# A change to a kernel

A Trainium2 kernel in raw Bass for eight cores. Each change is traced through the code before it is run; then its result is given, and at the end why.

## The inputs

From the reference program:

~~~python
kernel_name = 'mk_xattn_seq_d2_seqx_r8_3f70e7'
~~~

The reference program's inputs, by name, type and shape, before any split over the cores:

~~~text
x: float32 [32, 64, 256]
ctx_1024: float32 [32, 64, 128]
pos_1xS: int32 [1, 64]
mask_BxS_ik0: int32 [32, 64]
L0_xattn_W_mem: float32 [256, 128]
L0_xattn_W_gate: float32 [256, 512]
L0_xattn_b_gate: float32 [256]
L0_xattn_norm_w: float32 [256]
L1_xattn_ln_in_w: float32 [256]
L1_xattn_ln_post_attn_w: float32 [256]
L1_xattn_ln_post_cross_w: float32 [256]
L1_xattn_v_qkv: float32 [256, 768]
L1_xattn_l_qkv: float32 [256, 768]
L1_xattn_v_dense: float32 [256, 256]
L1_xattn_l_dense: float32 [256, 256]
L1_xattn_cq_w: float32 [256, 128]
L1_xattn_ckv_w: float32 [128, 256]
L1_xattn_cdense_w: float32 [128, 256]
L1_xattn_v_gate: float32 [256, 688]
L1_xattn_v_up: float32 [256, 688]
L1_xattn_v_down: float32 [688, 256]
L1_xattn_l_gate: float32 [256, 688]
L1_xattn_l_up: float32 [256, 688]
L1_xattn_l_down: float32 [688, 256]
~~~

## The kernel

This version passes the check below. Parts that the changes do not touch are left out, as marked.

~~~python
from contextlib import ExitStack
import concourse.bass as bass
from concourse import mybir
F32 = mybir.dt.float32
F32R = mybir.dt.float32r
I32 = mybir.dt.int32
ALU = mybir.AluOpType
ACT = mybir.ActivationFunctionType
AX_X = mybir.AxisListType.X
P = 128
B, S, D, C = 32, 64, 256, 128
CORES = 8
TOK = B * S // CORES
NT = TOK // P
KD = D // P
E = 2
HEADS = 16
HD, CHD = D // HEADS, C // HEADS
PAIRS = HEADS // 2
INNER = 688
FULL = INNER // P
LEFT = INNER - FULL * P
UNITS = FULL + 1
WIDE = 2 * P
PARTS = tuple(min(WIDE, INNER - at) for at in range(0, INNER, WIDE))
EPS = 1e-6
MASKED = -1e30
VB, CVB = 2 * HD + 2, 2 * CHD + 2
GU = 2 * INNER
QKV = 3 * D
STAGE = 8 * P
RING = 5
EPS_COL = D
AT_LN = P + S + 8
AT_TRIG = AT_LN + 3 * KD
AT_POS = AT_TRIG + 2 * HD
AT_MASK = AT_POS + S
FIXED = AT_MASK + 2 * NT
def build_program(nc, a, out):
    with ExitStack() as ctx:
        def sb(name, shape, dt=F32):
            return ctx.enter_context(nc.sbuf_tensor(name, shape, dt))
        def sem(name):
            return ctx.enter_context(nc.semaphore(name))
        def sems(name, n):
            return [sem(f"{name}{k}") for k in range(n)]
        qkv_hi, qkv_lo = sb("qkv_hi", [P, KD, E, QKV], F32R), sb("qkv_lo", [P, KD, E, QKV], F32R)
        gu_hi, gu_lo = sb("gu_hi", [P, KD * E * GU], F32R), sb("gu_lo", [P, KD * E * GU], F32R)
# ... lines 49 to 53 left out
        with (nc.sbuf_tensor("xw", [P, KD * C + KD * TOK], F32) as xw,
              nc.sbuf_tensor("cx", [P, TOK + 2 * C], F32) as cx,
              nc.sbuf_tensor("w_l0", [P, KD * D + 2 * D], F32) as w_l0,
              nc.sbuf_tensor("q0", [P, TOK], F32) as q0,
              nc.sbuf_tensor("p0", [P, 2, P], F32) as p0,
              nc.sbuf_tensor("am", [P, TOK], F32) as am,
              nc.sbuf_tensor("xn", [P, NT * D + D], F32) as xn):
            pass
        h = sb("h", [P, NT, INNER])
        h_hi, h_lo = sb("h_hi", [P, UNITS, TOK], F32R), sb("h_lo", [P, UNITS, TOK], F32R)
        t_hi, t_lo = sb("t_hi", [P, KD, E, TOK], F32R), sb("t_lo", [P, KD, E, TOK], F32R)
        f = sb("f", [P, NT, D + 1])
        res = sb("res", [P, NT, D + 1])
        sm = sb("sm", [P, NT, 2, 512])
        v_tok = sb("v_tok", [P, NT, D])
        q_t = sb("q_t", [P, NT, 2, P])
        kblk = sb("kblk", [P, NT, 2, 2, P])
        vblk = sb("vblk", [P, NT, 2, PAIRS, VB])
# ... lines 72 to 76 left out
        x2_t = sb("x2_t", [P, NT, KD, P])
        cq_t = sb("cq_t", [P, NT, P])
        cctx_n = sb("cctx_n", [P, NT, C])
        cctx_t = sb("cctx_t", [P, NT, P])
# ... lines 81 to 84 left out
        ln = fixed[:, AT_LN:AT_LN + 3 * KD].rearrange("p (n k) -> p n k", n=3)
        trig_tab = fixed[0:S, AT_TRIG:AT_TRIG + 2 * HD]
        pos_i = fixed[0:S, AT_POS:AT_POS + S].bitcast(I32)
        mask_in = fixed[:, AT_MASK:AT_MASK + 2 * NT].bitcast(I32).rearrange("p (n t) -> p n t", n=2)
        ident_r, causal_r = sb("ident_r", [P, P], F32R), sb("causal_r", [P, S], F32R)
        qkv_scale = sb("qkv_scale", [P, KD])
        b_row, ones_row = sb("b_row", [1, D]), sb("ones_row", [1, P])
        mask_is1, pick, pick_half = sb("mask_is1", [P, 2, NT]), sb("pick", [P, E, NT]), sb("pick_half", [P, E, NT])
        pos_f, pos_neg = sb("pos_f", [S, S]), sb("pos_neg", [S, S])
        onehot = sb("onehot", [S, 2, S])
        trig, trig_s = sb("trig", [P, 2, HD]), sb("trig_s", [P, NT, 2, HD])
        top0, sum0 = sb("top0", [P, NT]), sb("sum0", [P, 2, NT])
        top = sb("top", [P, NT, 2, 8])
        inv = sb("inv", [P, NT, PAIRS, 2])
        mean_sq, rms = sb("mean_sq", [P, 4, NT]), sb("rms", [P, 4, NT])
        both, minus_half = sb("both", [P, NT]), sb("minus_half", [P, 1])
        idle = sb("idle", [P, 2 * P], F32R)
        ps = ctx.enter_context(nc.psum_tensor("ps", [P, 8, 512], F32))
# ... lines 103 to 110 left out
        w_cdense, ln_mlp = w_late[:, at_cdense:at_cdense + D], w_late[:, at_cdense + D:]
        def SC(t, c):
            return 4 * t + c
        def G(t):
            return 4 * t + 2
        def H(t):
            return 4 * t + 3
        def part_bank(t, j):
            return (SC(t, 0), SC(t, 1), G(t))[j]
        def turned_bank(t, j):
            return (H(t), SC(t, 0), SC(t, 1))[j]
        SC0, P0T, GM, TRIG, Q0 = SC(0, 0), SC(0, 1), SC(1, 0), SC(1, 1), H(1)
        CK, CV = SC(0, 0), SC(0, 1)
        def tile(t):
            return slice(t * P, (t + 1) * P)
        def inner(n):
            return slice(0, P if n < FULL else LEFT)
        def blocks_of(j):
            return range(2 * j, 2 * j + (2 if j < len(PARTS) - 1 else UNITS - 2 * j))
        def gu_part(w, j, k, e):
            width = 2 * PARTS[j]
            at = KD * E * 2 * WIDE * j + (k * E + e) * width
            return w[:, at:at + width]
        chunks = [(a["w_qkv"][k, e], P, QKV, qkv_hi[:, k, e], qkv_lo[:, k, e]) for k in range(KD) for e in range(E)]
        DENSE_CHUNK = len(chunks)
        chunks += [(a["w_dense"], P, KD * E * D, dense_hi[:, :, :].rearrange("p k n -> p (k n)"),
                    dense_lo[:, :, :].rearrange("p k n -> p (k n)"))]
        GU_CHUNK = len(chunks)
# ... lines 139 to 143 left out
        DOWN_CHUNK = len(chunks)
# ... lines 145 to 149 left out
        def turn(n):
            return n // RING + 1
        def h_part(t, j):
            return h[:, t, j * WIDE:j * WIDE + PARTS[j]]
        def part_count(t, j):
            return t * len(PARTS) + j + 1
        def turned_parts(t, j):
            bank = ps[:, turned_bank(t, j), 0:2 * P].rearrange("p (n c) -> p n c", c=P)
            n = 2 * j
            if j < len(PARTS) - 1:
                return [(h_hi[:, n:n + 2, tile(t)], h_lo[:, n:n + 2, tile(t)], bank)]
            return [(h_hi[:, n, tile(t)], h_lo[:, n, tile(t)], bank[:, 0]),
                    (h_hi[0:LEFT, n + 1, tile(t)], h_lo[0:LEFT, n + 1, tile(t)], bank[0:LEFT, 1])]
        def down_chunk(n):
            return DOWN_CHUNK + (n // 2 if n < FULL else (FULL + 1) // 2)
        xw_in, cx_in, gxf_in, gate_m_in, b_in, xn_in, late_in = (
            sem(n) for n in "xw_in cx_in gxf_in gate_m_in b_in xn_in late_in".split())
        stored = sem("stored")
        raw_in, w_hi_r, w_lo_r = (sems(n, RING) for n in "raw_in w_hi_r w_lo_r".split())
        zeroed, filled, scale_r, cq_w_r = sem("zeroed"), sem("filled"), sem("scale_r"), sem("cq_w_r")
        pos_done, trig_mm, trig_r, gm_mm, gm_r = (sem(n) for n in "pos_done trig_mm trig_r gm_mm gm_r".split())
        mask_set, is1, pick_v, picks, half_r, diag_r = (
            sem(n) for n in "mask_set is1 pick_v picks half_r diag_r".split())
        ck_mm, ck_r, cv_r = sem("ck_mm"), sem("ck_r"), sem("cv_r")
        idle_set = sem("idle_set")
        q0_mm, q0_r, sc0_mm, top0_r, low0_r, exp0_r, sum0_r, inv0_r, p0_r = (
            sem(n) for n in "q0_mm q0_r sc0_mm top0_r low0_r exp0_r sum0_r inv0_r p0_r".split())
        p0t_mm, p0t_r, am_mm, am_r, mcz_mm, tanh_r, gated, fused, g_r = (
            sem(n) for n in "p0t_mm p0t_r am_mm am_r mcz_mm tanh_r gated fused g_r".split())
        sq_r, vsum_r, rms_r, x1_r = sems("sq_r", 4), sem("vsum_r"), sems("rms_r", 4), sem("x1_r")
        ft_mm, ft_hi, ft_lo, qk_mm, v_mm, v_r, vb_r = (
            sem(n) for n in "ft_mm ft_hi ft_lo qk_mm v_mm v_r vb_r".split())
        trigs_r, rope_parts, q_rope, k_rope, qt_mm, kt_mm, qt_r, kb_r = (
            sem(n) for n in "trigs_r rope_parts q_rope k_rope qt_mm kt_mm qt_r kb_r".split())
        strip_mm = sems("strip_mm", 2)
        s_mm, top_r, low_r, exp_r, pt_mm, pt_r = (sems(n, 2) for n in "s_mm top_r low_r exp_r pt_mm pt_r".split())
        pv_mm, inv_r, ctx_r = sems("pv_mm", 2), sems("inv_r", 2), sems("ctx_r", 2)
        ctxt_mm, ctx_hi_r, ctx_lo_r, dense_mm, x2_v, x2_r = (
            sem(n) for n in "ctxt_mm ctx_hi_r ctx_lo_r dense_mm x2_v x2_r".split())
        x2t_mm, x2t_r, cq_mm, cq_r = sem("x2t_mm"), sem("x2t_r"), sem("cq_mm"), sem("cq_r")
        cctxt_mm, cctxt_r, cd_mm, x3_r = sem("cctxt_mm"), sem("cctxt_r"), sem("cd_mm"), sem("x3_r")
        mi_r, mi_hi_r, mi_lo_r, mit_hi_mm, mit_lo_mm, mit_hi_r, mit_lo_r = (
            sem(n) for n in "mi_r mi_hi_r mi_lo_r mit_hi_mm mit_lo_mm mit_hi_r mit_lo_r".split())
        gu_mm, ht_mm, th_r, tg_r, h_r, h_hi_r, h_lo_r, down_mm, y_v, y_r = (
            sem(n) for n in "gu_mm ht_mm th_r tg_r h_r h_hi_r h_lo_r down_mm y_v y_r".split())
        def f32(ap):
            return ap.bitcast(F32)
        block = ctx.enter_context(nc.Block())
        @block.sync
        def _(sp):
            def load_chunk(n):
                src, rows, cols = chunks[n][:3]
                if n >= RING:
                    sp.wait_ge(w_lo_r[n % RING], turn(n - RING))
                sp.dma_start(stage[0:rows, n % RING, 0:cols], src).then_inc(raw_in[n % RING], 16)
            sp.dma_start(xw[:, :], a["xw"]).then_inc(xw_in, 16)
            sp.dma_start(cx[:, :], a["cx"]).then_inc(cx_in, 16)
            sp.dma_start(gxf[:, :], a["gxf"]).then_inc(gxf_in, 16)
            sp.dma_start(w_l0[:, 0:KD * D + D], a["w_gate_m"]).then_inc(gate_m_in, 16)
            sp.dma_start(b_row[:, :], a["b_gate"]).then_inc(b_in, 16)
            load_chunk(0)
            load_chunk(1)
# ... lines 212 to 222 left out
        def _(act):
            def copy(out_, in_, scale=1.0):
                return act.activation(out_, in_, ACT.Copy, scale=scale)
            def split_chunk(n):
                _, rows, cols, hi, _ = chunks[n]
                act.wait_ge(raw_in[n % RING], 16 * turn(n))
                copy(hi, stage[0:rows, n % RING, 0:cols]).then_inc(w_hi_r[n % RING], 1)
            def squares(n, t):
                return (sm[:, t, 0, :], sm[:, t, 1, :], kblk[:, t].rearrange("p m e n -> p (m e n)"),
                        vblk[:, t].rearrange("p b h c -> p (b h c)"))[n]
            def mean_square(n, t, x, width):
                act.activation(squares(n, t)[:, 0:width], x[:, t, 0:width],
                               ACT.Square, scale=float(D) ** -0.5,
                               accum_out=mean_sq[:, n, t:t + 1]).then_inc(sq_r[n], 1)
            def ck_blocks():
                act.wait_ge(ck_mm, 1)
                for m in range(4):
                    last = copy(ckblk[:, m, :], ps[:, CK, 0:TOK], consts[:, 2 + m:3 + m])
                last.then_inc(ck_r, 1)
            def q0_out():
                act.wait_ge(q0_mm, 1)
                copy(q0[:, :], ps[:, Q0, 0:TOK], float(D) ** -0.5).then_inc(q0_r, 1)
            def exp0():
                act.wait_ge(low0_r, 1)
                act.activation(p0[:, 0, :], p0[:, 0, :], ACT.Exp).then_inc(exp0_r, 1)
            def gm_out():
                act.wait_ge(gm_mm, 1)
                copy(w_ctx[:, D:2 * D], ps[:, GM, 0:D]).then_inc(gm_r, 1)
            def p0_t_out():
                act.wait_ge(p0t_mm, 1)
                copy(p0[:, 1, :], ps[:, P0T, 0:P]).then_inc(p0t_r, 1)
            def am_out(t):
                act.wait_ge(am_mm, t + 1)
                copy(am[:, tile(t)], ps[:, H(t), 0:P]).then_inc(am_r, 1)
            def trig_out():
                act.wait_ge(trig_mm, 1)
                copy(trig[:, :, :], ps[:, TRIG, 0:2 * HD]).then_inc(trig_r, 1)
            def mask_tables():
                act.wait_ge(gxf_in, 16)
                copy(ident_r[:, :], ident)
                copy(causal_r[:, :], causal).then_inc(mask_set, 1)
            def diagonals(t):
                act.wait_ge(picks, 1)
                for e in range(E):
                    last = copy(diag[:, t, e, :], ident, pick[:, e, t:t + 1])
                last.then_inc(diag_r, 1)
            def gate(t):
                act.wait_ge(mcz_mm, t + 1)
                act.activation(f[:, t, 0:D], ps[:, G(t), D:2 * D], ACT.Tanh, scale=0.5).then_inc(tanh_r, 1)
            def squares_f(t):
                act.wait_ge(fused, t + 1)
                mean_square(0, t, f, D + 1)
            def squares_g(t):
                act.wait_ge(g_r, t + 1)
                mean_square(1, t, res, D)
            def split_ft(t):
                act.wait_ge(ft_mm, t + 1)
                act.wait_ge(scale_r, 1)
                for k in range(KD):
                    copy(t_hi[:, k, :, tile(t)], ps[:, H(t), k * E * P:(k + 1) * E * P].rearrange("p (e n) -> p e n", e=E),
                         qkv_scale[:, k:k + 1]).then_inc(ft_hi, 1)
            def trig_scale(t):
                act.wait_ge(rms_r[1], t + 1)
                if t == 0:
                    act.wait_ge(trig_r, 1)
                copy(trig_s[:, t], trig[:, :, :], rms[:, 1, t:t + 1]).then_inc(trigs_r, 1)
            def residual(t):
                act.wait_ge(rms_r[0], t + 1)
                copy(res[:, t, 0:D], res[:, t, 0:D], rms[:, 0, t:t + 1]).then_inc(x1_r, 1)
            def values_out(t):
                act.wait_ge(v_mm, t + 1)
                act.wait_ge(rms_r[1], t + 1)
                copy(v_tok[:, t, :], ps[:, H(t), 0:D], rms[:, 1, t:t + 1]).then_inc(v_r, 1)
            def fill_vblk(t):
                act.wait_ge(v_r, t + 1)
                v = v_tok[:, t, :].rearrange("p (h e c) -> p h e c", h=PAIRS, e=2)
                for b in range(2):
                    for e in range(2):
                        last = copy(vblk[64 * e:64 * e + 64, t, b, :, e * HD:(e + 1) * HD], v[64 * b:64 * b + 64, :, e, :])
                last.then_inc(vb_r, 1)
            def q_out(t):
                act.wait_ge(qt_mm, t + 1)
                copy(q_t[:, t, :, :], ps[:, G(t), 0:2 * P]).then_inc(qt_r, 1)
            def probs(t, k, c):
                act.wait_ge(low_r[k], 2 * t + c + 1)
                if k == 1:
                    act.wait_ge(rms_r[2], t + 1)
                x = sm[:, t, c, :]
                act.activation(x, x, ACT.Exp, scale=float(HD) ** -0.5 if k == 0 else rms[:, 2, t:t + 1]
                               ).then_inc(exp_r[k], 1)
            def probs_t_out(t, k, c):
                act.wait_ge(pt_mm[k], 2 * t + c + 1)
                copy(sm[:, t, c, :], ps[:, SC(t, c), :]).then_inc(pt_r[k], 1)
            def ctx_t_out(t):
                act.wait_ge(ctxt_mm, t + 1)
                copy(ctx_hi[:, t], ps[:, G(t), 0:D].rearrange("p (k n) -> p k n", k=KD)).then_inc(ctx_hi_r, 1)
            def squares_x2(t):
                act.wait_ge(x2_r, t + 1)
                mean_square(2, t, res, D + 1)
            def x2_t_out(t):
                act.wait_ge(x2t_mm, t + 1)
                copy(x2_t[:, t], ps[:, G(t), 0:D]).then_inc(x2t_r, 1)
            def cq_out(t):
                act.wait_ge(cq_mm, t + 1)
                copy(cq_t[:, t, :], ps[:, G(t), 2 * P:3 * P], float(CHD) ** -0.5).then_inc(cq_r, 1)
            def cctx_t_out(t):
                act.wait_ge(cctxt_mm, t + 1)
                copy(cctx_t[:, t, :], ps[:, G(t), 3 * P:4 * P]).then_inc(cctxt_r, 1)
            def squares_x3(t):
                act.wait_ge(x3_r, t + 1)
                mean_square(3, t, res, D + 1)
            def mi_high(t):
                act.wait_ge(mi_r, t + 1)
                act.wait_ge(rms_r[3], t + 1)
                copy(mi_hi[:, t, :], f[:, t, 0:D], rms[:, 3, t:t + 1]).then_inc(mi_hi_r, 1)
            def mi_high_out(t):
                act.wait_ge(mit_hi_mm, t + 1)
                copy(t_hi[:, :, :, tile(t)], ps[:, G(t), :].rearrange("p (k e n) -> p k e n", k=KD, e=E)
                     ).then_inc(mit_hi_r, 1)
            def tanh_part(t, j):
                act.wait_ge(gu_mm, part_count(t, j))
                act.activation(h_part(t, j), ps[:, part_bank(t, j), 0:PARTS[j]], ACT.Tanh, scale=0.5).then_inc(th_r, 1)
            def split_h(t, j):
                act.wait_ge(ht_mm, part_count(t, j))
                for hi, _, turned in turned_parts(t, j):
                    last = copy(hi, turned)
                last.then_inc(h_hi_r, 1)
            act.preload_act_table(ACT.Exp)
            q0_out()
            exp0()
            diagonals(0)
            diagonals(1)
            gm_out()
            p0_t_out()
            am_out(0)
            am_out(1)
# ... lines 359 to 437 left out
        def _(dve):
            def split_hi(n):
                _, rows, cols, hi, _ = chunks[n]
                dve.wait_ge(raw_in[n % RING], 16 * turn(n))
                dve.tensor_copy(hi, stage[0:rows, n % RING, 0:cols]).then_inc(w_hi_r[n % RING], 1)
            def split_lo(n):
                _, rows, cols, hi, lo = chunks[n]
                dve.wait_ge(w_hi_r[n % RING], turn(n))
                dve.tensor_tensor(lo, stage[0:rows, n % RING, 0:cols], f32(hi), ALU.subtract).then_inc(w_lo_r[n % RING], 1)
            def lo_part(out_, full, hi_part):
                return dve.tensor_tensor(out_, full, f32(hi_part), ALU.subtract)
            def weighted_sum(out_, in0, factor, in1):
                return dve.scalar_tensor_tensor(out=out_, in0=in0, scalar=factor, in1=in1, op0=ALU.mult, op1=ALU.add)
            def idle_zeros():
                dve.memset(f32(idle[:, :]), 0.0).then_inc(idle_set, 1)
            def fixed_columns():
                for x in (f, res):
                    dve.memset(x[:, :, EPS_COL:EPS_COL + 1], (EPS * D) ** 0.5)
                dve.memset(ones_row[:, :], 1.0).then_inc(zeroed, 1)
            def ones_in_blocks():
                dve.wait_ge(zeroed, 2)
                for e in range(2):
                    dve.memset(vblk[64 * e:64 * e + 64, :, :, :, 2 * HD + e:2 * HD + e + 1], 1.0)
                    last = dve.memset(cvblk[64 * e:64 * e + 64, :, :, :, 2 * CHD + e:2 * CHD + e + 1], 1.0)
                last.then_inc(filled, 1)
            def softmax0_and_picks():
                sc0 = ps[:, SC0, 0:P].rearrange("p (t s) -> p t s", s=S)
                p = p0[:, 0, :].rearrange("p (t s) -> p t s", s=S)
                dve.wait_ge(sc0_mm, 1)
                dve.tensor_reduce(top0[:, :], sc0, AX_X, ALU.max).then_inc(top0_r, 1)
                dve.wait_ge(top0_r, 1)
                dve.tensor_tensor(p, sc0, top0[:, :].unsqueeze(2).to_broadcast([P, NT, S]),
                                  ALU.subtract).then_inc(low0_r, 1)
                dve.wait_ge(gxf_in, 16)
                dve.tensor_scalar(mask_is1[:, :, :], mask_in, 1.0, None, ALU.is_equal).then_inc(is1, 1)
                dve.wait_ge(is1, 1)
                dve.scalar_tensor_tensor(out=pick[:, 0, :], in0=mask_is1[:, 0, :], scalar=consts[:, 6:7],
                                         in1=mask_is1[:, 1, :], op0=ALU.mult, op1=ALU.mult).then_inc(pick_v, 1)
                dve.wait_ge(exp0_r, 1)
                dve.tensor_reduce(sum0[:, 0, :], p, AX_X, ALU.add).then_inc(sum0_r, 1)
                dve.wait_ge(pick_v, 1)
                dve.tensor_scalar(pick[:, 1, :], pick[:, 0, :], -1.0, 1.0, ALU.mult, ALU.add).then_inc(picks, 1)
                dve.wait_ge(sum0_r, 1)
                dve.reciprocal(sum0[:, 1, :], sum0[:, 0, :]).then_inc(inv0_r, 1)
                dve.wait_ge(picks, 1)
                dve.tensor_scalar(pick_half[:, :, :], pick[:, :, :], 0.5, None, ALU.mult).then_inc(half_r, 1)
                dve.wait_ge(inv0_r, 1)
                dve.tensor_tensor(p, p, sum0[:, 1, :].unsqueeze(2).to_broadcast([P, NT, S]), ALU.mult).then_inc(p0_r, 1)
            def positions():
                dve.wait_ge(gxf_in, 16)
                dve.tensor_copy(pos_f[:, :], pos_i).then_inc(pos_done, 1)
                dve.wait_ge(pos_done, 1)
                dve.tensor_scalar(pos_neg[:, :], pos_f[:, :], 0.0, float(S), ALU.is_lt, ALU.mult).then_inc(pos_done, 1)
                dve.wait_ge(pos_done, 2)
                dve.tensor_tensor(pos_f[:, :], pos_f[:, :], pos_neg[:, :], ALU.add).then_inc(pos_done, 1)
                dve.wait_ge(pos_done, 3)
                dve.tensor_scalar(pos_f[:, :], pos_f[:, :], 0.0, float(S - 1), ALU.max, ALU.min).then_inc(pos_done, 1)
                dve.wait_ge(pos_done, 4)
                dve.tensor_scalar(onehot[:, :, :], pos_f[:, :].unsqueeze(1).to_broadcast([S, 2, S]),
                                  consts[0:S, 7:8], None, ALU.is_equal).then_inc(pos_done, 1)
            def fuse(t):
# ... lines 499 to 505 left out
            def weigh(t):
                dve.wait_ge(fused, t + 1)
                dve.wait_ge(xn_in, 16)
                dve.tensor_tensor(res[:, t, 0:D], f[:, t, 0:D], norm0, ALU.mult).then_inc(g_r, 1)
            def split_ft(t):
                dve.wait_ge(ft_hi, KD * (t + 1))
                for k in range(KD):
                    dve.scalar_tensor_tensor(
                        out=t_lo[:, k, :, tile(t)], in0=ps[:, H(t), k * E * P:(k + 1) * E * P].rearrange("p (e n) -> p e n", e=E),
                        scalar=qkv_scale[:, k:k + 1], in1=f32(t_hi[:, k, :, tile(t)]), op0=ALU.mult, op1=ALU.subtract
                    ).then_inc(ft_lo, 1)
            def rotary(t, part):
                dve.wait_ge(trigs_r, t + 1)
                dve.wait_ge(qk_mm, t + 1)
                cols = slice(part * D, (part + 1) * D)
                ra, rb, qk = sm[:, t, 0, cols], ps[:, SC(t, part), 0:D], ps[:, G(t), cols]
                dve.tensor_tensor(ra.rearrange("p (h c) -> p h c", c=HD), qk.rearrange("p (h c) -> p h c", c=HD),
                                  trig_s[:, t, 0, :].unsqueeze(1).to_broadcast([P, HEADS, HD]), ALU.mult)
                q, r = (x.rearrange("p (h e c) -> p h e c", h=HEADS, e=2) for x in (qk, rb))
                for e in range(2):
                    sin = trig_s[:, t, 1, e * HD // 2:(e + 1) * HD // 2]
                    last = dve.tensor_tensor(r[:, :, e, :], q[:, :, 1 - e, :],
                                             sin.unsqueeze(1).to_broadcast([P, HEADS, HD // 2]), ALU.mult)
                last.then_inc(rope_parts, 1)
                dve.wait_ge(rope_parts, 2 * t + (1 if part else 2))
                dve.tensor_tensor(ra, ra, rb, ALU.add).then_inc(k_rope if part else q_rope, 1)
            def k_out(t):
                dve.wait_ge(kt_mm, t + 1)
                k = ps[:, H(t), D:2 * D].rearrange("p (m n) -> p m n", m=2)
                dve.tensor_tensor(kblk[:, t], k.unsqueeze(2).to_broadcast([P, 2, 2, P]),
                                  consts[:, 0:2].unsqueeze(1).unsqueeze(3).to_broadcast([P, 2, 2, P]), ALU.mult).then_inc(kb_r, 1)
            def less_top(t, k, c):
                src = ps[:, SC(t, c), :].rearrange("p (g s) -> p g s", s=S)
                to = sm[:, t, c, :].rearrange("p (g s) -> p g s", s=S)
                highest = top[:, t, c, :]
                dve.wait_ge(s_mm[k], 2 * t + c + 1)
                dve.tensor_reduce(highest, src, AX_X, ALU.max).then_inc(top_r[k], 1)
                dve.wait_ge(top_r[k], 2 * t + c + 1)
                dve.tensor_tensor(to, src, highest.unsqueeze(2).to_broadcast([P, 8, S]),
                                  ALU.subtract).then_inc(low_r[k], 1)
            def context(t, k):
                width, block_, to = ((HD, VB, ctx_n), (CHD, CVB, cctx_n))[k]
                dve.wait_ge(pv_mm[k], t + 1)
                pv = ps[:, H(t), 0:PAIRS * block_].rearrange("p (h c) -> p h c", c=block_)
                dve.reciprocal(inv[:, t, :, :], pv[:, :, 2 * width:block_]).then_inc(inv_r[k], 1)
                dve.wait_ge(inv_r[k], t + 1)
                to = to[:, t, :].rearrange("p (h e c) -> p h e c", h=PAIRS, e=2)
                for e in range(2):
                    last = dve.tensor_tensor(to[:, :, e, :], pv[:, :, e * width:(e + 1) * width],
                                             inv[:, t, :, e:e + 1].to_broadcast([P, PAIRS, width]), ALU.mult)
                last.then_inc(ctx_r[k], 1)
            def cv_blocks():
# ... lines 558 to 564 left out
            def ctx_t_low(t):
                dve.wait_ge(ctx_hi_r, t + 1)
                lo_part(ctx_lo[:, t], ps[:, G(t), 0:D].rearrange("p (k n) -> p k n", k=KD), ctx_hi[:, t]).then_inc(ctx_lo_r, 1)
            def add_dense(t):
                dve.wait_ge(x1_r, t + 1)
# ... lines 570 to 574 left out
            def x3_weigh(t):
                dve.wait_ge(x3_r, t + 1)
                dve.wait_ge(late_in, 16)
                dve.tensor_tensor(f[:, t, 0:D], res[:, t, 0:D], ln_mlp, ALU.mult).then_inc(mi_r, 1)
            def add_cross(t):
                dve.wait_ge(cd_mm, t + 1)
                dve.tensor_tensor(res[:, t, 0:D], ps[:, H(t), 0:D], res[:, t, 0:D], ALU.add).then_inc(x3_r, 1)
            def mi_low(t):
                dve.wait_ge(mi_hi_r, t + 1)
                dve.scalar_tensor_tensor(out=mi_lo[:, t, :], in0=f[:, t, 0:D], scalar=rms[:, 3, t:t + 1],
                                         in1=f32(mi_hi[:, t, :]), op0=ALU.mult, op1=ALU.subtract).then_inc(mi_lo_r, 1)
            def mi_low_out(t):
                dve.wait_ge(mit_lo_mm, t + 1)
                dve.tensor_copy(t_lo[:, :, :, tile(t)], ps[:, H(t), :].rearrange("p (k e n) -> p k e n", k=KD, e=E)
                                ).then_inc(mit_lo_r, 1)
# ... lines 590 to 596 left out
            def h_low(t, j):
                dve.wait_ge(h_hi_r, part_count(t, j))
                for hi, lo, turned in turned_parts(t, j):
                    last = lo_part(lo, turned, hi)
                last.then_inc(h_lo_r, 1)
            def result(t):
# ... lines 603 to 609 left out
                    dve.wait_ge(down_mm, t + 2)
                weighted_sum(y[:, t, :], second, pick_half[:, 1, t:t + 1], res[:, t, 0:D]).then_inc(y_r, 1)
            idle_zeros()
            fixed_columns()
            ones_in_blocks()
            softmax0_and_picks()
            positions()
            split_hi(0)
            split_lo(0)
            split_lo(1)
            fuse(0)
            weigh(0)
            fuse(1)
# ... lines 623 to 674 left out
        def _(pool):
            def split_lo(n):
                _, rows, cols, hi, lo = chunks[n]
                pool.wait_ge(w_hi_r[n % RING], turn(n))
                pool.tensor_tensor(lo, stage[0:rows, n % RING, 0:cols], f32(hi), ALU.subtract).then_inc(w_lo_r[n % RING], 1)
            def root(n, t):
                pool.wait_ge(sq_r[n], t + 1)
                pool.tensor_tensor(rms[:, n, t:t + 1], mean_sq[:, n, t:t + 1], minus_half[:, :], ALU.pow
                                   ).then_inc(rms_r[n], 1)
# ... lines 684 to 691 left out
            def zero_blocks():
                pool.memset(minus_half[:, :], -0.5)
                pool.memset(vblk[:, :, :, :, :], 0.0)
                pool.memset(cvblk[:, :, :, :, :], 0.0).then_inc(zeroed, 1)
            def qkv_scales():
                pool.wait_ge(gxf_in, 16)
                pool.tensor_tensor(qkv_scale[:, :], ln[:, 0, :], ln[:, 2, :], ALU.mult).then_inc(scale_r, 1)
            def cross_q_weights():
                pool.wait_ge(late_in, 16)
                for k in range(KD):
                    last = pool.tensor_tensor(w_cq[:, k * C:(k + 1) * C], w_cq[:, k * C:(k + 1) * C],
                                              ln[:, 1, k:k + 1].to_broadcast([P, C]), ALU.mult)
                last.then_inc(cq_w_r, 1)
# ... lines 705 to 727 left out
        def _(pe):
            def mm(o, lhs, rhs, start=True, stop=True):
                return pe.matmul(o, lhs, rhs, start=start, stop=stop, skip_group_check=True)
            def product(o, lh, ll, rh, rl, start=False, stop=False):
                mm(o, lh, rh, start, False)
                mm(o, lh, rl, False, False)
                return mm(o, ll, rh, False, stop)
            def keep_warm(n, bank):
                for _ in range(n):
                    mm(ps[:, bank, 0:2 * P], idle[:, 0:P], idle[:, :])
            def idle_product(bank):
                mm(ps[:, bank, 0:2 * P], idle[:, 0:P], idle[:, :])
            def warm_start():
                idle_product(H(0))
            def warm_gate():
                idle_product(P0T)
            def warm_scores(t):
                pe.wait_ge(qt_r, t + 1)
                idle_product(G(t))
            def warm_dense(t):
                pe.wait_ge(ctx_lo_r, t + 1)
                idle_product(G(t))
            def warm_cross(t):
                pe.wait_ge(x2_r, t + 1)
                idle_product(H(t))
            def warm_probs(t):
                pe.wait_ge(cq_r, t + 1)
                idle_product(G(t))
            def warm_norm():
                pe.wait_ge(pt_r[1], 1)
                idle_product(SC(0, 0))
            def gate_bias(t):
                pe.wait_ge(zeroed, 2)
                pe.wait_ge(b_in, 16)
                mm(ps[:, G(t), D:2 * D], ones_row[:, :], b_row[:, :], False, False)
            def q0_product():
                pe.wait_ge(xw_in, 16)
                for k in range(KD):
                    last = mm(ps[:, Q0, 0:TOK], w_mem[:, k * C:(k + 1) * C], x_t[:, k, :], k == 0, k == KD - 1)
                last.then_inc(q0_mm, 1)
            def gm_product():
                pe.wait_ge(gate_m_in, 16)
                for k in range(KD):
                    last = mm(ps[:, GM, 0:D], w_mem[:, k * C:(k + 1) * C], w_gate_m[:, k * D:(k + 1) * D], k == 0, k == KD - 1)
                last.then_inc(gm_mm, 1)
            def trig_product():
                pe.wait_ge(pos_done, 5)
                mm(ps[:, TRIG, 0:2 * HD], onehot[:, :, :], trig_tab).then_inc(trig_mm, 1)
            def gate_x(t, k):
                pe.wait_ge(gxf_in, 16)
                z = ps[:, G(t), D:2 * D]
                mm(z, x_t[:, k, tile(t)], w_gate_x[:, k * D:(k + 1) * D], k == 0, False)
            def scores0():
                pe.wait_ge(q0_r, 1)
# ... lines 782 to 787 left out
            def probs0_t():
                pe.wait_ge(p0_r, 1)
                pe.transpose(ps[:, P0T, 0:P], p0[:, 0, :], ident).then_inc(p0t_mm, 1)
# ... lines 791 to 797 left out
            def context_gate(t):
                pe.wait_ge(gm_r, 1)
                pe.wait_ge(am_r, t + 1)
                mm(ps[:, G(t), :], am[:, tile(t)], w_ctx, False, True).then_inc(mcz_mm, 1)
            def ctx_kv():
                pe.wait_ge(late_in, 16)
# ... lines 804 to 808 left out
            def fused_t(t):
                pe.wait_ge(fused, t + 1)
                pe.wait_ge(diag_r, t + 1)
                for k in range(KD):
                    last = mm(ps[:, H(t), k * E * P:(k + 1) * E * P], f[:, t, k * P:(k + 1) * P], f32(diag[:, t]))
                last.then_inc(ft_mm, 1)
            def qkv_high(t, k):
                pe.wait_ge(ft_hi, KD * t + k + 1)
                for e in range(E):
                    pe.wait_ge(w_lo_r[(k * E + e) % RING], turn(k * E + e))
                    mm(ps[:, G(t), :], t_hi[:, k, e, tile(t)], qkv_hi[:, k, e, 0:2 * D], k + e == 0, False)
                    mm(ps[:, G(t), :], t_hi[:, k, e, tile(t)], qkv_lo[:, k, e, 0:2 * D], False, False)
            def qkv_low(t):
                for k in range(KD):
                    pe.wait_ge(ft_lo, KD * t + k + 1)
                    for e in range(E):
                        last = mm(ps[:, G(t), :], t_lo[:, k, e, tile(t)], qkv_hi[:, k, e, 0:2 * D], False, k + e == KD + E - 2)
                last.then_inc(qk_mm, 1)
            def qkv_values(t):
# ... lines 828 to 833 left out
                last.then_inc(v_mm, 1)
            def mask(t, idle_products=0):
                if t == 0:
                    pe.wait_ge(mask_set, 1)
                    pe.wait_ge(am_r, 1)
                keep_warm(idle_products, SC(t, 0))
                for c in range(2):
                    mm(ps[:, SC(t, c), :], ident_r[:, :], causal_r[:, :].unsqueeze(1).to_broadcast([P, 8, S]), True, False)
            def keys_t(t, idle_products=0):
                pe.wait_ge(v_r, t + 1)
                keep_warm(idle_products, H(t))
                pe.wait_ge(k_rope, t + 1)
                for i in range(2, 4):
                    last = pe.transpose(ps[:, H(t), i * P:(i + 1) * P], sm[:, t, 0, i * P:(i + 1) * P], ident)
                last.then_inc(kt_mm, 1)
            def queries_t(t):
                pe.wait_ge(q_rope, t + 1)
                for i in range(2):
                    last = pe.transpose(ps[:, G(t), i * P:(i + 1) * P], sm[:, t, 0, i * P:(i + 1) * P], ident)
                last.then_inc(qt_mm, 1)
            def scores(t):
                pe.wait_ge(qt_r, t + 1)
                pe.wait_ge(kb_r, t + 1)
                for j in range(4):
                    if j >= 2:
                        pe.wait_ge(strip_mm[0], 2 * t + j - 1)
                    for m in range(2):
                        for b in range(2):
                            r, s = slice(32 * j, 32 * j + 32), slice(b * S, (b + 1) * S)
                            at = j // 2 * 2 * P + m * P
                            last = mm(ps[64 * b:64 * b + 64, SC(t, j % 2), at:at + P], q_t[r, t, m, s],
                                      kblk[r, t, m, :, s], False, True)
                    last.then_inc((strip_mm, s_mm)[j // 2][0], 1)
            def cross_scores(t):
                pe.wait_ge(cq_r, t + 1)
                pe.wait_ge(ck_r, 1)
                pe.wait_ge(cv_r, 1)
                for j in range(4):
                    if j >= 2:
                        pe.wait_ge(strip_mm[1], 2 * t + j - 1)
                    for b in range(2):
                        r, s = slice(32 * j, 32 * j + 32), slice(b * S, (b + 1) * S)
                        last = mm(ps[64 * b:64 * b + 64, SC(t, j % 2), j // 2 * 2 * P:(j // 2 + 1) * 2 * P], cq_t[r, t, s],
                                  ckblk[r, :, t * P + b * S:t * P + (b + 1) * S])
                    last.then_inc((strip_mm, s_mm)[j // 2][1], 1)
            def probs_t(t, k, c):
                pe.wait_ge(exp_r[k], 2 * t + c + 1)
                for i in range(4):
                    last = pe.transpose(ps[:, SC(t, c), i * P:(i + 1) * P], sm[:, t, c, i * P:(i + 1) * P], ident)
                last.then_inc(pt_mm[k], 1)
            def values(t, k, c):
                pe.wait_ge(pt_r[k], 2 * t + c + 1)
                if k == 0 and c == 0:
                    pe.wait_ge(filled, 1)
                    pe.wait_ge(vb_r, t + 1)
                blocks, width = ((vblk, VB), (cvblk, CVB))[k]
                for h in range(PAIRS):
                    j, m = (h % 4, h // 4) if k == 0 else (h // 2, h % 2)
                    if j % 2 != c:
                        continue
                    at = j // 2 * 2 * P + m * P
                    for b in range(2):
                        last = mm(ps[64 * b:64 * b + 64, H(t), h * width:(h + 1) * width],
                                  sm[:, t, j % 2, at + b * S:at + (b + 1) * S], blocks[:, t, b, h, :])
                if c == 1:
                    last.then_inc(pv_mm[k], 1)
            def context_t(t):
                pe.wait_ge(ctx_r[0], t + 1)
                for k in range(KD):
                    last = pe.transpose(ps[:, G(t), k * P:(k + 1) * P], ctx_n[:, t, k * P:(k + 1) * P], ident)
                last.then_inc(ctxt_mm, 1)
            def dense(t):
                pe.wait_ge(w_lo_r[DENSE_CHUNK % RING], turn(DENSE_CHUNK))
                pe.wait_ge(ctx_hi_r, t + 1)
                for k in range(KD):
                    mm(ps[:, H(t), :], ctx_hi[:, t, k, :], dense_hi[:, k, :], k == 0, False)
                    mm(ps[:, H(t), :], ctx_hi[:, t, k, :], dense_lo[:, k, :], False, False)
                pe.wait_ge(ctx_lo_r, t + 1)
                for k in range(KD):
                    last = mm(ps[:, H(t), :], ctx_lo[:, t, k, :], dense_hi[:, k, :], False, k == KD - 1)
                last.then_inc(dense_mm, 1)
            def cross_input_t(t):
                pe.wait_ge(x2_r, t + 1)
                for k in range(KD):
                    last = pe.transpose(ps[:, G(t), k * P:(k + 1) * P], res[:, t, k * P:(k + 1) * P], ident)
                last.then_inc(x2t_mm, 1)
            def cross_q(t):
                pe.wait_ge(x2t_r, t + 1)
                pe.wait_ge(cq_w_r, 1)
                for k in range(KD):
                    last = mm(ps[:, G(t), 2 * P:3 * P], w_cq[:, k * C:(k + 1) * C], x2_t[:, t, k, :], k == 0, k == KD - 1)
                last.then_inc(cq_mm, 1)
            def cross_context_t(t):
                pe.wait_ge(ctx_r[1], t + 1)
                pe.transpose(ps[:, G(t), 3 * P:4 * P], cctx_n[:, t, :], ident).then_inc(cctxt_mm, 1)
            def cross_dense(t):
                pe.wait_ge(cctxt_r, t + 1)
                mm(ps[:, H(t), 0:D], cctx_t[:, t, :], w_cdense).then_inc(cd_mm, 1)
            def mlp_input_t(t):
                pe.wait_ge(mi_hi_r, t + 1)
                for k in range(KD):
                    last = mm(ps[:, G(t), k * E * P:(k + 1) * E * P], mi_hi[:, t, k * P:(k + 1) * P], diag[:, t])
                last.then_inc(mit_hi_mm, 1)
                pe.wait_ge(mi_lo_r, t + 1)
                pe.wait_ge(x3_r, t + 1)
                for k in range(KD):
                    last = mm(ps[:, H(t), k * E * P:(k + 1) * E * P], mi_lo[:, t, k * P:(k + 1) * P], diag[:, t])
                last.then_inc(mit_lo_mm, 1)
# ... lines 942 to 962 left out
            def down(t):
                parts = [(H(t), slice(0, E * D))] if t < NT - 1 else [(H(t), slice(0, D)), (G(t), slice(D, E * D))]
                for bank, cols in parts:
# ... lines 966 to 973 left out
                    last.then_inc(down_mm, 1)
            pe.wait_ge(idle_set, 1)
            keep_warm(12, H(0))
            q0_product()
# ... lines 978 to 1047 left out
            warm_dense(0)
            cross_input_t(0)
            warm_scores(1)
            warm_scores(1)
# ... lines 1052 to 1056 left out
            warm_scores(1)
            warm_scores(1)
            warm_scores(1)
            context_t(1)
            cross_q(0)
            dense(1)
            cross_scores(0)
            cross_input_t(1)
            cross_q(1)
            cross_scores(1)
            probs_t(0, 1, 0)
            probs_t(0, 1, 1)
            warm_cross(0)
            warm_cross(0)
            warm_cross(0)
            warm_cross(0)
            warm_cross(0)
            warm_cross(0)
            warm_cross(0)
            warm_cross(0)
            warm_cross(0)
            warm_cross(0)
            values(0, 1, 0)
            values(0, 1, 1)
            probs_t(1, 1, 0)
            warm_probs(0)
            warm_probs(0)
            warm_probs(0)
            warm_probs(0)
            warm_probs(0)
            warm_probs(0)
            cross_context_t(0)
            probs_t(1, 1, 1)
            cross_dense(0)
            warm_cross(1)
            warm_cross(1)
            warm_cross(1)
            warm_cross(1)
            warm_cross(1)
            warm_cross(1)
            warm_cross(1)
            warm_cross(1)
            warm_cross(1)
            warm_cross(1)
            values(1, 1, 0)
            values(1, 1, 1)
            mlp_input_t(0)
            warm_probs(1)
            warm_probs(1)
            warm_probs(1)
# ... lines 1107 to 1134 left out
def kernel(**inputs):
# ... lines 1136 to 1139 left out
    def by_k(w):
        return w.reshape(-1, P, w.shape[1]).transpose(1, 0, 2).reshape(P, -1)
# ... lines 1142 to 1197 left out
    a = {n: nc.dram_tensor(f"in_{n}", x.shape, mybir.dt.from_np(x.dtype), kind="ExternalInput").ap()
         for n, x in {**shared, **per_core[0]}.items()}
    out = nc.dram_tensor("out_y", (NT, P, D), F32, kind="ExternalOutput").ap()
# ... lines 1201 to 1205 left out
~~~

## The check

Each version is built for the chip and then run in the instruction-level simulator with its race detector on. The run must end, and the outputs must be finite and agree with the reference within bounds. A version can fail by a data race, a semaphore race, a deadlock, NaN or inf, wrong values, a read of memory that it has not written, or a refusal by the build. The simulator fills memory that was never written with NaN and refuses most reads of bytes that still belong to an earlier tile. The race detector takes semaphore waits and drains, with what follows from them, as order. Queue order serves between TensorE's matmuls and transposes, except in the row-tile case below; on another engine it does not order a compute instruction's write after an earlier compute instruction's read, whatever the distance. It also counts as data races, when nothing orders them, two engines on one PSUM bank and 32-partition quadrant, reads included; two matmuls from different row tiles of one tiling mode into one bank and quadrant; and two Pool instructions in which different Q7 cores both read or both write the same 16 partitions, the cores being counted from each operand's start partition. A wait on an engine's compute instruction covers its earlier compute instructions. Most reads of SBUF or PSUM bytes last written under another tensor's name are refused, padding included.

## Change 1, to the kernel above

~~~diff
--- before.py
+++ after.py
@@ -57,6 +57,8 @@
               nc.sbuf_tensor("q0", [P, TOK], F32) as q0,
               nc.sbuf_tensor("p0", [P, 2, P], F32) as p0,
               nc.sbuf_tensor("am", [P, TOK], F32) as am,
+              nc.sbuf_tensor("b_hi", [1, D], F32R) as b_hi,
+              nc.sbuf_tensor("b_lo", [1, D], F32R) as b_lo,
               nc.sbuf_tensor("xn", [P, NT * D + D], F32) as xn):
             pass
         h = sb("h", [P, NT, INNER])
@@ -88,7 +90,8 @@
         mask_in = fixed[:, AT_MASK:AT_MASK + 2 * NT].bitcast(I32).rearrange("p (n t) -> p n t", n=2)
         ident_r, causal_r = sb("ident_r", [P, P], F32R), sb("causal_r", [P, S], F32R)
         qkv_scale = sb("qkv_scale", [P, KD])
-        b_row, ones_row = sb("b_row", [1, D]), sb("ones_row", [1, P])
+        b_row = sb("b_row", [1, D])
+        ones_row = sb("ones_row", [1, P], F32R)
         mask_is1, pick, pick_half = sb("mask_is1", [P, 2, NT]), sb("pick", [P, E, NT]), sb("pick_half", [P, E, NT])
         pos_f, pos_neg = sb("pos_f", [S, S]), sb("pos_neg", [S, S])
         onehot = sb("onehot", [S, 2, S])
@@ -115,6 +118,10 @@
             return 4 * t + 2
         def H(t):
             return 4 * t + 3
+        def strip_bank(t, j):
+            return (SC(t, 0), SC(t, 1), G(t), H(t))[j]
+        def half_banks(t, c):
+            return ps[:, strip_bank(t, 2 * c):strip_bank(t, 2 * c) + 2, 0:2 * P]
         def part_bank(t, j):
             return (SC(t, 0), SC(t, 1), G(t))[j]
         def turned_bank(t, j):
@@ -171,7 +178,7 @@
         mask_set, is1, pick_v, picks, half_r, diag_r = (
             sem(n) for n in "mask_set is1 pick_v picks half_r diag_r".split())
         ck_mm, ck_r, cv_r = sem("ck_mm"), sem("ck_r"), sem("cv_r")
-        idle_set = sem("idle_set")
+        idle_set, b_hi_r, b_lo_r = sem("idle_set"), sem("b_hi_r"), sem("b_lo_r")
         q0_mm, q0_r, sc0_mm, top0_r, low0_r, exp0_r, sum0_r, inv0_r, p0_r = (
             sem(n) for n in "q0_mm q0_r sc0_mm top0_r low0_r exp0_r sum0_r inv0_r p0_r".split())
         p0t_mm, p0t_r, am_mm, am_r, mcz_mm, tanh_r, gated, fused, g_r = (
@@ -181,7 +188,6 @@
             sem(n) for n in "ft_mm ft_hi ft_lo qk_mm v_mm v_r vb_r".split())
         trigs_r, rope_parts, q_rope, k_rope, qt_mm, kt_mm, qt_r, kb_r = (
             sem(n) for n in "trigs_r rope_parts q_rope k_rope qt_mm kt_mm qt_r kb_r".split())
-        strip_mm = sems("strip_mm", 2)
         s_mm, top_r, low_r, exp_r, pt_mm, pt_r = (sems(n, 2) for n in "s_mm top_r low_r exp_r pt_mm pt_r".split())
         pv_mm, inv_r, ctx_r = sems("pv_mm", 2), sems("inv_r", 2), sems("ctx_r", 2)
         ctxt_mm, ctx_hi_r, ctx_lo_r, dense_mm, x2_v, x2_r = (
@@ -242,6 +248,9 @@
             def q0_out():
                 act.wait_ge(q0_mm, 1)
                 copy(q0[:, :], ps[:, Q0, 0:TOK], float(D) ** -0.5).then_inc(q0_r, 1)
+            def bias_high():
+                act.wait_ge(b_in, 16)
+                copy(b_hi[:, :], b_row[:, :]).then_inc(b_hi_r, 1)
             def exp0():
                 act.wait_ge(low0_r, 1)
                 act.activation(p0[:, 0, :], p0[:, 0, :], ACT.Exp).then_inc(exp0_r, 1)
@@ -349,6 +358,7 @@
                 last.then_inc(h_hi_r, 1)
             act.preload_act_table(ACT.Exp)
             q0_out()
+            bias_high()
             exp0()
             diagonals(0)
             diagonals(1)
@@ -453,7 +463,7 @@
             def fixed_columns():
                 for x in (f, res):
                     dve.memset(x[:, :, EPS_COL:EPS_COL + 1], (EPS * D) ** 0.5)
-                dve.memset(ones_row[:, :], 1.0).then_inc(zeroed, 1)
+                dve.memset(f32(ones_row[:, :]), 1.0).then_inc(zeroed, 1)
             def ones_in_blocks():
                 dve.wait_ge(zeroed, 2)
                 for e in range(2):
@@ -483,6 +493,9 @@
                 dve.tensor_scalar(pick_half[:, :, :], pick[:, :, :], 0.5, None, ALU.mult).then_inc(half_r, 1)
                 dve.wait_ge(inv0_r, 1)
                 dve.tensor_tensor(p, p, sum0[:, 1, :].unsqueeze(2).to_broadcast([P, NT, S]), ALU.mult).then_inc(p0_r, 1)
+            def bias_low():
+                dve.wait_ge(b_hi_r, 1)
+                lo_part(b_lo[:, :], b_row[:, :], b_hi[:, :]).then_inc(b_lo_r, 1)
             def positions():
                 dve.wait_ge(gxf_in, 16)
                 dve.tensor_copy(pos_f[:, :], pos_i).then_inc(pos_done, 1)
@@ -535,13 +548,13 @@
                 dve.tensor_tensor(kblk[:, t], k.unsqueeze(2).to_broadcast([P, 2, 2, P]),
                                   consts[:, 0:2].unsqueeze(1).unsqueeze(3).to_broadcast([P, 2, 2, P]), ALU.mult).then_inc(kb_r, 1)
             def less_top(t, k, c):
-                src = ps[:, SC(t, c), :].rearrange("p (g s) -> p g s", s=S)
-                to = sm[:, t, c, :].rearrange("p (g s) -> p g s", s=S)
-                highest = top[:, t, c, :]
+                src = half_banks(t, c).rearrange("p j (g s) -> p j g s", s=S)
+                to = sm[:, t, c, :].rearrange("p (j g s) -> p j g s", j=2, s=S)
+                highest = top[:, t, c, :].rearrange("p (j g) -> p j g", j=2)
                 dve.wait_ge(s_mm[k], 2 * t + c + 1)
                 dve.tensor_reduce(highest, src, AX_X, ALU.max).then_inc(top_r[k], 1)
                 dve.wait_ge(top_r[k], 2 * t + c + 1)
-                dve.tensor_tensor(to, src, highest.unsqueeze(2).to_broadcast([P, 8, S]),
+                dve.tensor_tensor(to, src, highest.unsqueeze(3).to_broadcast([P, 2, 4, S]),
                                   ALU.subtract).then_inc(low_r[k], 1)
             def context(t, k):
                 width, block_, to = ((HD, VB, ctx_n), (CHD, CVB, cctx_n))[k]
@@ -613,6 +626,7 @@
             fixed_columns()
             ones_in_blocks()
             softmax0_and_picks()
+            bias_low()
             positions()
             split_hi(0)
             split_lo(0)
@@ -742,7 +756,7 @@
             def warm_gate():
                 idle_product(P0T)
             def warm_scores(t):
-                pe.wait_ge(qt_r, t + 1)
+                pe.wait_ge(low_r[0], 2 * t + 2)
                 idle_product(G(t))
             def warm_dense(t):
                 pe.wait_ge(ctx_lo_r, t + 1)
@@ -751,15 +765,16 @@
                 pe.wait_ge(x2_r, t + 1)
                 idle_product(H(t))
             def warm_probs(t):
-                pe.wait_ge(cq_r, t + 1)
+                pe.wait_ge(low_r[1], 2 * t + 2)
                 idle_product(G(t))
             def warm_norm():
                 pe.wait_ge(pt_r[1], 1)
                 idle_product(SC(0, 0))
             def gate_bias(t):
                 pe.wait_ge(zeroed, 2)
-                pe.wait_ge(b_in, 16)
-                mm(ps[:, G(t), D:2 * D], ones_row[:, :], b_row[:, :], False, False)
+                pe.wait_ge(b_lo_r, 1)
+                for part in (b_hi, b_lo):
+                    mm(ps[:, G(t), D:2 * D], ones_row[:, :], part[:, :], False, False)
             def q0_product():
                 pe.wait_ge(xw_in, 16)
                 for k in range(KD):
@@ -837,8 +852,11 @@
                     pe.wait_ge(mask_set, 1)
                     pe.wait_ge(am_r, 1)
                 keep_warm(idle_products, SC(t, 0))
-                for c in range(2):
-                    mm(ps[:, SC(t, c), :], ident_r[:, :], causal_r[:, :].unsqueeze(1).to_broadcast([P, 8, S]), True, False)
+                causal_rows(t, 0)
+            def causal_rows(t, c):
+                for j in range(2 * c, 2 * c + 2):
+                    mm(ps[:, strip_bank(t, j), 0:2 * P], ident_r[:, :],
+                       causal_r[:, :].unsqueeze(1).to_broadcast([P, 4, S]), True, False)
             def keys_t(t, idle_products=0):
                 pe.wait_ge(v_r, t + 1)
                 keep_warm(idle_products, H(t))
@@ -854,28 +872,26 @@
             def scores(t):
                 pe.wait_ge(qt_r, t + 1)
                 pe.wait_ge(kb_r, t + 1)
-                for j in range(4):
-                    if j >= 2:
-                        pe.wait_ge(strip_mm[0], 2 * t + j - 1)
-                    for m in range(2):
+                causal_rows(t, 1)
+                for m in range(2):
+                    for j in range(4):
                         for b in range(2):
                             r, s = slice(32 * j, 32 * j + 32), slice(b * S, (b + 1) * S)
-                            at = j // 2 * 2 * P + m * P
-                            last = mm(ps[64 * b:64 * b + 64, SC(t, j % 2), at:at + P], q_t[r, t, m, s],
+                            last = mm(ps[64 * b:64 * b + 64, strip_bank(t, j), m * P:(m + 1) * P], q_t[r, t, m, s],
                                       kblk[r, t, m, :, s], False, True)
-                    last.then_inc((strip_mm, s_mm)[j // 2][0], 1)
+                        if m == 1 and j % 2 == 1:
+                            last.then_inc(s_mm[0], 1)
             def cross_scores(t):
                 pe.wait_ge(cq_r, t + 1)
                 pe.wait_ge(ck_r, 1)
                 pe.wait_ge(cv_r, 1)
                 for j in range(4):
-                    if j >= 2:
-                        pe.wait_ge(strip_mm[1], 2 * t + j - 1)
                     for b in range(2):
                         r, s = slice(32 * j, 32 * j + 32), slice(b * S, (b + 1) * S)
-                        last = mm(ps[64 * b:64 * b + 64, SC(t, j % 2), j // 2 * 2 * P:(j // 2 + 1) * 2 * P], cq_t[r, t, s],
+                        last = mm(ps[64 * b:64 * b + 64, strip_bank(t, j), 0:2 * P], cq_t[r, t, s],
                                   ckblk[r, :, t * P + b * S:t * P + (b + 1) * S])
-                    last.then_inc((strip_mm, s_mm)[j // 2][1], 1)
+                    if j % 2 == 1:
+                        last.then_inc(s_mm[1], 1)
             def probs_t(t, k, c):
                 pe.wait_ge(exp_r[k], 2 * t + c + 1)
                 for i in range(4):
@@ -883,18 +899,20 @@
                 last.then_inc(pt_mm[k], 1)
             def values(t, k, c):
                 pe.wait_ge(pt_r[k], 2 * t + c + 1)
+                if c == 0:
+                    pe.wait_ge(low_r[k], 2 * t + 2)
                 if k == 0 and c == 0:
                     pe.wait_ge(filled, 1)
                     pe.wait_ge(vb_r, t + 1)
                 blocks, width = ((vblk, VB), (cvblk, CVB))[k]
                 for h in range(PAIRS):
                     j, m = (h % 4, h // 4) if k == 0 else (h // 2, h % 2)
-                    if j % 2 != c:
+                    if j // 2 != c:
                         continue
-                    at = j // 2 * 2 * P + m * P
+                    at = j % 2 * 2 * P + m * P
                     for b in range(2):
                         last = mm(ps[64 * b:64 * b + 64, H(t), h * width:(h + 1) * width],
-                                  sm[:, t, j % 2, at + b * S:at + (b + 1) * S], blocks[:, t, b, h, :])
+                                  sm[:, t, c, at + b * S:at + (b + 1) * S], blocks[:, t, b, h, :])
                 if c == 1:
                     last.then_inc(pv_mm[k], 1)
             def context_t(t):
@@ -1060,12 +1078,6 @@
             context_t(1)
             cross_q(0)
             dense(1)
-            cross_scores(0)
-            cross_input_t(1)
-            cross_q(1)
-            cross_scores(1)
-            probs_t(0, 1, 0)
-            probs_t(0, 1, 1)
             warm_cross(0)
             warm_cross(0)
             warm_cross(0)
@@ -1076,6 +1088,22 @@
             warm_cross(0)
             warm_cross(0)
             warm_cross(0)
+            cross_scores(0)
+            cross_input_t(1)
+            cross_q(1)
+            warm_cross(1)
+            warm_cross(1)
+            warm_cross(1)
+            warm_cross(1)
+            warm_cross(1)
+            warm_cross(1)
+            warm_cross(1)
+            warm_cross(1)
+            warm_cross(1)
+            warm_cross(1)
+            cross_scores(1)
+            probs_t(0, 1, 0)
+            probs_t(0, 1, 1)
             values(0, 1, 0)
             values(0, 1, 1)
             probs_t(1, 1, 0)
@@ -1088,16 +1116,6 @@
             cross_context_t(0)
             probs_t(1, 1, 1)
             cross_dense(0)
-            warm_cross(1)
-            warm_cross(1)
-            warm_cross(1)
-            warm_cross(1)
-            warm_cross(1)
-            warm_cross(1)
-            warm_cross(1)
-            warm_cross(1)
-            warm_cross(1)
-            warm_cross(1)
             values(1, 1, 0)
             values(1, 1, 1)
             mlp_input_t(0)
~~~

### Trace

1. Hunks in order.
- Overlay `with`: adds `b_hi` and `b_lo` ([1, 256] F32R), which moves `xn`.
- `ones_row` becomes F32R.
- `strip_bank` gives banks 4t to 4t+3; `half_banks` gives two banks, columns 0:256.
- Semaphores: adds `b_hi_r` and `b_lo_r`, drops `strip_mm`.
- ACT: adds `bias_high` after `q0_out`.
- DVE: memset of `ones_row` through `f32`; `bias_low` after `softmax0_and_picks`; `less_top` reads two banks.
- PE waits: `warm_scores` and `warm_probs` wait on `low_r`.
- PE bias: `gate_bias` is two products.
- PE scores: `mask` covers SC banks only, `causal_rows(t, 1)` is in `scores`, and both score loops use four banks.
- PE values: new strip mapping, and a `low_r` wait at c = 0.
- PE order: ten `warm_cross(0)` now precede `cross_scores(0)`, and ten `warm_cross(1)` precede `cross_scores(1)`.

2. Overlay bytes with TOK = 256 and NT = 2, relative to the overlay start: `xw` 0-3072, `cx` to 5120, `w_l0` to 9216, `q0` to 10240, `p0` to 11264, `am` to 12288, `b_hi` to 13312, `b_lo` to 14336, `xn` to 17408. The later `h` takes 5504 bytes, `h_hi` 6144 (to 11648) and `h_lo` 6144 (to 17792). Does `xn` now reach `t_hi`, which is written early? No: `t_hi` begins at 17792. Bias and `xn` lie wholly under `h_lo`, whose printed writer `h_low` follows `h_hi_r`, `ht_mm` and the MLP chain. The chain from gate bias through `mcz_mm`, `fused`, `ft_mm` and onward precedes it. The total does not grow, since the later tensors already extend past the temporary ones.

3. Who writes the bias parts before their read? `copy(b_hi[:, :], b_row[:, :])` waits `b_in` 16 and increments `b_hi_r`. `lo_part(b_lo...)` waits `b_hi_r` 1; both SBUF inputs start at partition 0, so the quadrants agree. PE waits `b_lo_r` 1, which covers both writes transitively. `ones_row` is written by DVE, covered by `zeroed` 2 (one increment from DVE, one from Pool). The stationary operand is [1, 128] and the moving one [1, 256], both F32R, the pairing that `idle` also uses with a bitcast memset. Hi plus lo restores the bias nearly to fp32, so the value is safe.

4. Can `b_lo_r` close a cycle? DVE reaches `bias_low` after `sc0_mm`, `exp0_r` and `p0_r`. ACT reaches `exp0` after `bias_high`, which needs only a DMA. The softmax needs only `scores0` from PE. A cycle would exist only if `gate_bias` preceded `scores0` in the PE list; lines 978 to 1047 are left out, and so is part of `scores0`. The load order (cx second, bias fifth) suits scores first, but proves nothing. This remains a small unseen risk.

5. Bias flags: `gate_x` with k = 0 starts bank G(t), and both bias products use start False on the same D:2D columns, so they add. The doubled call adds hi once and lo once. `context_gate` finds the lower half's bits clear and overwrites there.

6. Bank and row tile conflicts in self scores, t = 0. Strip j goes to bank j with row tile 32j: rows 0:32 to bank 0, 32:64 to bank 1, 64:96 to bank 2, 96:128 to bank 3. For m = 0 and then m = 1 each bank sees only its own row tile; b = 0 and 1 use partitions 0:64 and 64:128. For t = 1 the banks are 4 to 7. Cross scores use the same pairing. Dropping `strip_mm` therefore leaves no different-row-tile pair in a bank, and no printed wait still names it.

7. Do the masks survive? `causal_rows` gives each bank one start=True product on 0:256, setting bits on all quadrants; scores use start=False and add at m*128. `mask` now writes columns 0:256 of its former banks at its former position, after which `scores` writes G and H. Is anything still reading G or H then? In G, the `rotary` reads end with `q_rope`/`k_rope` and the `q_out` read with `qt_r`; in H, `values_out` ends with `v_r` (waited in `keys_t`) and `k_out` with `kb_r`. `pe.wait_ge(qt_r, t + 1)` and `pe.wait_ge(kb_r, t + 1)` stand before `causal_rows(t, 1)`. Closed.

8. `s_mm[0]` increments at m = 1, j = 1 and j = 3: values 1, 2 for t = 0 and 3, 4 for t = 1. `less_top` waits 2t+c+1. At value 1 DVE reads banks 0 and 1 while PE writes 2 and 3. TensorE matmuls complete in program order, per the Trainium skill's TensorE page, so strip 0 is also done. In the cross loop j = 1 and j = 3 give the same counts.

9. Shapes: `half_banks` is [128, 2, 256], rearranged to [128, 2, 4, 64]; the reduce over X gives [128, 2, 4], matching `highest`. The broadcast to [P, 2, 4, S] matches `to`. That is three free dimensions, and only one PSUM tensor input. The Trainium skill's advanced details page says one instruction may read several PSUM banks on this chip.

10. Mapping: strip j lands in `sm[:, t, j // 2]` at (j % 2)*256 + m*128. `values` selects `j // 2 != c` to skip and reads `at = j % 2 * 2 * P + m * P`. Self head pair h = 6: j = 2, m = 1, half 1, offset 128, equal to bank G, columns 128:256. Cross h = 7: j = 3, m = 1, half 1, offset 384. Both agree.

11. Transposes write SC(t, c) after `exp_r`. For c = 0, DVE may still read G and H, which are other banks; for c = 1, bank SC(t, 1) was read in half 0, already finished. Values write H(t), which half 1 reads; `pe.wait_ge(low_r[k], 2 * t + 2)` at c = 0 closes that. Its producer needs only `s_mm`, already issued.

12. Idle products. `warm_cross(0)` writes H(0) after `x2_r` 1, then `cross_scores(0)` starts that bank afresh; likewise for t = 1 after `x2_r` 2, whose `dense(1)` comes earlier. G(t) is free for cross scores: `cross_q` waited `x2t_r`, and `cross_scores` waits `cq_r`. `warm_probs(0)` waits `low_r[1]` 2 and follows the scores. No remaining printed idle product falls on unread scores.

13. `warm_scores(1)` waits `low_r[0]` 4. Would it hang? Only if placed before `scores(1)`, which is left out. The printed calls follow `cross_input_t(0)` and stand near `context_t(1)`, whose values need `scores(1)`. That position suggests the scores were issued already, without showing it.

14. `cross_context_t(0)` writes G(0) after `ctx_r[1]` 1, and `cross_dense(0)` writes H(0) after `cctxt_r` 1; both lie past the half 1 reads and the PV reads. `mlp_input_t(0)` is unaffected.

15. Weighing: the riskiest new access is the values write to H(t) against the half 1 read, closed by the `low_r` wait at c = 0. The remaining doubt is the hidden PE order for `gate_bias` and `warm_scores`, where a misplaced call would deadlock. No printed line shows a fault, so a pass is forecast.

Verdict before the run: it passes the check (chance of passing: 82 in 100).

### Result

The version passed the check.

## Why change 1 passed

A near version failed with a data race:

~~~text
RaceCondition: Single-core race (core 0)
WRITE(t_hi) without proper synchronization with prior op READ(xn) which is DVE instruction #29, but this WRITE is only synchronized with DVE instructions through #28.
Prior Instruction I-347 : DVE TensorTensor wait:S[xn_in]>=16 out=[dt.float32@res_set:[[514, 128], [1, 256]]] in=[dt.float32@f_set:[[514, 128], [1, 256]], dt.float32@xn_set+512:[[768, 128], [1, 256]]] op=AluOpType.mult  update:S[g_r]++1
[cut]
~~~

From that version to this one:

~~~diff
--- before.py
+++ after.py
@@ -58,5 +58,4 @@
               nc.sbuf_tensor("p0", [P, 2, P], F32) as p0,
               nc.sbuf_tensor("am", [P, TOK], F32) as am,
-              nc.sbuf_tensor("b_row", [1, D], F32) as b_row,
               nc.sbuf_tensor("b_hi", [1, D], F32R) as b_hi,
               nc.sbuf_tensor("b_lo", [1, D], F32R) as b_lo,
@@ -92,4 +91,5 @@
         ident_r, causal_r = sb("ident_r", [P, P], F32R), sb("causal_r", [P, S], F32R)
         qkv_scale = sb("qkv_scale", [P, KD])
+        b_row = sb("b_row", [1, D])
         ones_row = sb("ones_row", [1, P], F32R)
         mask_is1, pick, pick_half = sb("mask_is1", [P, 2, NT]), sb("pick", [P, E, NT]), sb("pick_half", [P, E, NT])
~~~

The place most easily broken is the overlay, whose end must stay below `t_hi`. Here `b_row = sb("b_row", [1, D])` has its own space, and only `b_hi` and `b_lo` (1024 bytes each) are added before `xn`. `xn` then spans bytes 14336 to 17408 from the overlay start. `h`, `h_hi` and `h_lo` end at 5504 + 6144 + 6144 = 17792, where `t_hi` begins, so 384 bytes remain.

The near version also put `b_row` in the overlay. `xn` then ran from 15360 to 18432 and reached 640 bytes into `t_hi`. The message's read at `xn_set+512` starts 2048 bytes into `xn`: `norm0`, at 17408 to 18432, is read by `weigh`.

ACT's `split_ft` writes `t_hi` after `ft_mm`, which follows `fused`. `weigh` comes after `fuse` on DVE and signals `g_r`, so `fused` does not cover it. This fits "only synchronized with DVE instructions through #28" against read #29. The message does not print the writer, so `split_ft` is likely.

The deciding rule is the check's: a write over bytes that another engine has read needs a wait or a drain, or what follows from them, that covers the earlier read. In the passing version `xn` lies under `h_lo`, written only in the MLP.

The new score banks also hold: one row tile per bank, and `pe.wait_ge(low_r[k], 2 * t + 2)` before values write `H(t)`.

The trace in hindsight. The forecast was right. Step 2 decided it: it found `xn` ending at 17408 and `t_hi` starting at 17792, and those sums recount correctly. It did not point out that the `norm0` read in `weigh` comes after `fused`, the reason a small overrun races.

Step 11 is false in "Its producer needs only `s_mm`": `less_top` also waits `top_r[k]`, which its own `tensor_reduce` increments, so no cycle follows.

Steps 4 and 13 rested on unseen PE order, and step 5 assumed the unprinted order of `gate_x` and `gate_bias`. The pass settles in the simulator that neither `b_lo_r` nor `low_r` deadlocks and that the bias accumulates correctly. A chip run was not run.

To carry over. When buffers are added to an overlay of temporary tensors, add up where its last tensor ends against the start of each later tensor above it. If it crosses one, check that the new writer's wait covers the last read of the crossed bytes, not just an earlier instruction on the reader's engine.
